# A change to a kernel

A Trainium2 kernel in raw Bass. Each change is traced through the code before it is run; then its result is given, and at the end why.

## The inputs

From the reference program:

~~~python
kernel_name = 'mk_gnn_preln_d4_gnn_r32_c1ab6c'
~~~

The reference program's inputs, by name, type and shape:

~~~text
x: float32 [3125, 128]
src: int32 [103125]
dst: int32 [103125]
edge_type_8: int32 [103125]
L0_gnn_W_root: float32 [128, 128]
L0_gnn_W_rel: float32 [128, 128]
L0_gnn_b_rel: float32 [128]
L0_gnn_gamma: float32 [128]
L0_gnn_beta: float32 [128]
L1_gnn_W_self0: float32 [128, 128]
L1_gnn_W_neigh0: float32 [128, 128]
L1_gnn_b0: float32 [128]
L1_gnn_W_self1: float32 [128, 128]
L1_gnn_W_neigh1: float32 [128, 128]
L1_gnn_b1: float32 [128]
L2_gnn_W_src: float32 [128, 128]
L2_gnn_b_src: float32 [128]
L2_gnn_W_dst: float32 [128, 128]
L2_gnn_b_dst: float32 [128]
L2_gnn_att: float32 [8, 16]
L2_gnn_bias_out: float32 [128]
L2_gnn_ln_gamma: float32 [128]
L2_gnn_ln_beta: float32 [128]
L3_gnn_w1: float32 [8, 128, 128]
L3_gnn_sl1: float32 [128, 128]
L3_gnn_b1: float32 [128]
L3_gnn_w2: float32 [8, 128, 128]
L3_gnn_sl2: float32 [128, 128]
L3_gnn_b2: float32 [128]
~~~

## The kernel

This version passes the check below. Parts that the changes do not touch are left out, as marked.

~~~python
from contextlib import ExitStack
import concourse.bass as bass
from concourse import mybir
F32 = mybir.dt.float32
I32 = mybir.dt.int32
F16 = mybir.dt.float16
B16 = mybir.dt.bfloat16
ALU = mybir.AluOpType
ACT = mybir.ActivationFunctionType
AX = mybir.AxisListType
ENG = mybir.EngineType
P = 128
N = 3125
E = 103125
NT = -(-N // P)
NP = NT * P
# ... lines 17 to 40 left out
HI = NT
WD = 4
CELLS = HI * WD
KT = 7
STEPS_OF = 19
SLOTS = STEPS_OF + 1
EPOCHS = 84
MOMENTS_FROM, VARIANCE_AT, ROOT_AT, SHIFT_AT, RELU_FROM = 16, 42, 44, 48, 54
STEPS = EPOCHS * STEPS_OF
QUARTER = STEPS // 4
GROUP = 4
WINDOWS = EPOCHS // GROUP
SPANNED = GROUP * STEPS_OF + 1
CHUNK = 112
# ... lines 55 to 57 left out
assert (WINDOWS - 1) * GROUP * STEPS_OF - (ET - 1) >= CHUNK and RELU_FROM + NT <= EPOCHS
assert EPOCHS % GROUP == 0 and STEPS % 4 == 0 and STEPS >= ET + BLOCKS - 1 and KT * P >= BLOCKS
assert BLOCKS * WD >= N and SLOTS % 4 == 0 and SLOTS // 4 * CELLS <= 512
# ... lines 61 to 64 left out
    def after(self, *marks):
        if self.n:
            self.eng.wait_ge(self.sem, self.n)
        for sem, n in marks:
            self.eng.wait_ge(sem, n)
        return self.eng
    def need(self, *marks):
        for sem, n in marks:
            self.eng.wait_ge(sem, n)
        return self.eng
    def did(self, ins):
        ins.then_inc(self.sem, 1)
        self.n += 1
        return (self.sem, self.n)
# ... lines 79 to 83 left out
    def did(self, ins):
        ins.then_inc(self.sem, 16)
        self.n += 16
        return (self.sem, self.n)
    def now(self):
        return (self.sem, self.n)
def build(nc, a, out):
    with ExitStack() as ctx:
# ... lines 92 to 95 left out
        V = Lane(nc.vector, sem("s_dve"))
        A = Lane(nc.scalar, sem("s_act"))
        T = Lane(nc.tensor, sem("s_pe"))
        G = Lane(nc.gpsimd, sem("s_pool"))
# ... lines 100 to 113 left out
        B1T = trio[:, NP:2 * NP]
        B1 = B1T.rearrange("p (t d) -> p t d", d=P)
# ... lines 116 to 127 left out
        below = {n: sb("tiles_" + n, [P, PAIRS]) for n in ("begun", "ended")}
# ... lines 129 to 135 left out
        zeros = sb("zeros", [P, 512], F16)
# ... lines 137 to 150 left out
        sums = ctx.enter_context(nc.psum_tensor("sums", [P, BANKS * 512], F32))
# ... lines 152 to 155 left out
        adj = dram("adj", [P, (KT * P + SPANNED) * CELLS])
        xs_t, xd_t = dram("xs_t", [NP, RW]), dram("xd_t", [W, RW])
        rel_t = [dram(f"rel_table{j}", [R * NP, P]) for j in (0, 1)]
        rel_tile = dram("rel_tile", [KT * P, P], F16)
        seg_tile = dram("seg_tile", [KT * P, SEG])
        piece_t = dram("piece_t", [HEADS, ET, 4])
        scale_t = dram("scale_t", [PW, HEADS])
        s_in = Dma(sem("s_in"))
        s_x = Dma(sem("s_x"))
        s_par = Dma(sem("s_par"))
        mz = V.did(V.after().memset(X[:, NT - 1, :], 0.0))
        V.did(V.after().memset(srcs[:, ET:ET + U], 0))
        V.did(V.after().memset(rel[:, ET:ET + U], 0.0))
        V.did(V.after().memset(relidx[:, ET:ET + U], 0))
        d0z = V.did(V.after().memset(d0[:, ET:ET + U + 1], 0))
        V.did(V.after().memset(zeros[:, :], 0.0))
        onz = V.did(V.after().memset(ones[:, :], 1.0))
        dense = ExitStack()
        def tmp(stack, name, shape, dt=F32):
            return stack.enter_context(nc.sbuf_tensor(name, shape, dt))
        ground = ExitStack()
        arena = tmp(ground, "chunk_and_window", [P, CHUNK * CELLS])
# ... lines 178 to 184 stand in the diff
        twice = invdeg[:, (4 + 2 * KT) * P:(4 + 3 * KT) * P].rearrange("p (k e) -> p k e", e=P)
        seg = HT[:, 0:KT * 3 * P].rearrange("p (k a e) -> p k a e", k=KT, a=3)
        epochrow = tmp(dense, "epochrow", [1, WINDOWS, 16], I32)
        windowrow = tmp(dense, "windowrow", [1, WINDOWS], I32)
        early = ExitStack()
        srow = arena[:, 0:KT * P].bitcast(I32).rearrange("p (k e) -> p k e", e=P)
        lower = arena[:, KT * P:KT * P + KT * ET // 2].bitcast(B16)
        past = arena[:, 3720:3720 + KT * STEPS // 2].bitcast(B16).rearrange("p (k s) -> p k s", s=STEPS)
        iota_si = arena[:, 3720 + KT * STEPS // 2:3720 + KT * STEPS // 2 + STEPS].bitcast(I32)
        drow = tmp(early, "dst_rows", [P, KT, P], I32)
        dlast = tmp(early, "dst_last", [P, ET], I32)
        hi_i = tmp(early, "hi_i", [P, 2, KT, P], I32)
        digits = tmp(early, "digits", [P, 4, KT, P], B16)
        at_tile = past
        ones16 = tmp(early, "ones16", [P, P], B16)
        iota_s = tmp(early, "iota_s", [P, STEPS], F16)
        ts = tmp(early, "step_tile", [P, STEPS], F16)
        iota_ci = tmp(early, "iota_ci", [P, CELLS], I32)
        pid_i = tmp(early, "pid_i", [P, KT], I32)
# ... lines 204 to 210 stand in the diff
        nc.sync.wait_ge(*d0z)
        s_tabin, s_dlast = Dma(sem("s_tabin")), Dma(sem("s_dst_last"))
        s_dlast.did(nc.sync.dma_start(dlast[:, :], a["dst_last"].to_broadcast([P, ET])))
        s_tabin.did(nc.sync.dma_start(srow[:, :, :], a["src_rows"]))
        s_tabin.did(nc.sync.dma_start(drow[:, :, :], a["dst_rows"]))
        s_tabin.did(nc.sync.dma_start(twice.bitcast(I32), a["next_rows"]))
        nc.sync.wait_ge(*mz)
        s_x.did(nc.sync.dma_start(X[:, 0:NT - 1, :], a["x"][0:(NT - 1) * P, :].rearrange("(t p) d -> p t d", p=P)))
        s_x.did(nc.sync.dma_start(X[0:LAST, NT - 1, :], a["x"][(NT - 1) * P:N, :]))
        raw = {"L1_s0": a["L1_gnn_W_self0"], "L1_n0": a["L1_gnn_W_neigh0"],
               "L1_s1": a["L1_gnn_W_self1"], "L1_n1": a["L1_gnn_W_neigh1"]}
        wraw = {n: invdeg[:, j * P:(j + 1) * P] for j, n in enumerate(raw)}
        for n, src in raw.items():
            s_par.did(nc.sync.dma_start(wraw[n], src))
        for dst, k in ((Wt["L0_rel"], "L0_gnn_W_rel"), (Wt["L0_root"], "L0_gnn_W_root"),
                       (w_sd[:, 0:P], "L2_gnn_W_src"), (w_sd[:, RW:RW + P], "L2_gnn_W_dst"),
# ... lines 227 to 232 left out
        s_par.did(nc.sync.dma_start(bfull["L2_att"][:, :],
                                    a["L2_gnn_att"].rearrange("h (a c) -> a (h c)", a=1).to_broadcast([P, P])))
        for dst, k in ((bfull["L1_b0"], "L1_gnn_b0"), (bfull["L1_b1"], "L1_gnn_b1"),
                       (b_sd[:, 0:P], "L2_gnn_b_src"), (b_sd[:, RW:RW + P], "L2_gnn_b_dst"),
                       (bfull["L2_bias_out"], "L2_gnn_bias_out"), (bfull["L2_ln_gamma"], "L2_gnn_ln_gamma"),
                       (bfull["L2_ln_beta"], "L2_gnn_ln_beta")):
            s_par.did(nc.sync.dma_start(dst[:, :], a[k].rearrange("(a d) -> a d", a=1).to_broadcast([P, P])))
        s_in.did(nc.sync.dma_start(srcs[:, 0:ET], a["src_col"]))
        s_in.did(nc.sync.dma_start(relidx[:, 0:ET], a["type_col"]))
        s_in.did(nc.sync.dma_start(rel[:, 0:ET].bitcast(I32), a["dst_col"]))
        s_in.did(nc.sync.dma_start(d0[:, 0:ET], a["dst_first"].to_broadcast([P, ET])))
        s_in.did(nc.sync.dma_start(pieced[:, :], a["piece_col"]))
        pio = G.did(G.after().iota(pid_i[:, :], pattern=[[P, KT]], base=0, channel_multiplier=1))
        sio = G.did(G.after().iota(iota_si[:, :], pattern=[[1, STEPS]], base=0, channel_multiplier=0))
        io = G.did(G.after().iota(iota_i[:, :], pattern=[[1, P]], base=0, channel_multiplier=0))
        cio = G.did(G.after().iota(iota_ci[:, :], pattern=[[1, CELLS]], base=1, channel_multiplier=0))
        G.did(G.after().memset(ident[:, :], 0.0))
        idn = G.did(G.after().affine_select(out=ident[:, :], in_=ident[:, :], compare_op=ALU.not_equal, fill=1.0,
                                            base=0, pattern=[[-1, P]], channel_multiplier=1))
        paired = G.did(G.after().iota(pairrow[:, :, :], pattern=[[U, IT + 1], [1, 16]], base=0, channel_multiplier=0))
# ... lines 253 to 259 stand in the diff
        V.did(V.after().memset(ones16[:, :], 1.0))
        V.after(s_dlast.now())
        for g in range(KT):
            m = V.did(nc.vector.tensor_scalar(lower[:, g * ET:(g + 1) * ET], dlast[:, :], first_d[:, g:g + 1], 0.0,
                                              ALU.is_lt, ALU.add, accum_out=starts[:, g:g + 1]))
        V.did(V.after().scalar_tensor_tensor(out=starts[:, :], in0=starts[:, :], scalar=float(ET - 1), in1=pid[:, :],
                                             op0=ALU.min, op1=ALU.add))
        V.after(ios)
        for g in range(KT):
            m = V.did(nc.vector.tensor_scalar(past[:, g, :], iota_s[:, :], starts[:, g:g + 1], None, ALU.is_ge))
        T.need(m)
        for j in range(4):
            for g in range(KT):
                counted = nc.tensor.matmul(pb[j][:, 0:QUARTER], ones16[:, :], past[:, g, j * QUARTER:(j + 1) * QUARTER],
                                           start=(g == 0), stop=(g == KT - 1))
        counted = T.did(counted)
        def quarters(t):
# ... lines 277 to 279 left out
        A.did(A.after(hs).activation(digits[:, 1], hi_i[:, 0], ACT.Copy))
        A.did(A.after().activation(digits[:, 3], hi_i[:, 1], ACT.Copy, scale=float(P)))
        V.did(V.after().scalar_tensor_tensor(out=digits[:, 0], in0=hi_i[:, 0], scalar=-float(P), in1=srow[:, :, :],
                                             op0=ALU.mult, op1=ALU.add))
        dg = V.did(V.after().scalar_tensor_tensor(out=digits[:, 2], in0=hi_i[:, 1], scalar=-float(P), in1=drow[:, :, :],
                                                  op0=ALU.mult, op1=ALU.add))
        V.did(V.after(counted).tensor_scalar(quarters(bs[:, :]), bank[:, 0:4, 0:QUARTER], -1.0, None, ALU.add))
        bsd = V.now()
        V.did(V.after().tensor_tensor(ts[:, :], iota_s[:, :], bs[:, :], ALU.subtract))
# ... lines 289 to 295 left out
        G.did(G.after().tensor_tensor(seg[:, :, 1, 1:P], dstf[:, :, 1:P], dstf[:, :, 0:P - 1], ALU.subtract))
        G.did(G.after().tensor_scalar(seg[:, :, 0, :], seg[:, :, 1, :], 1.0, -BIG, ALU.min, ALU.mult))
        G.did(G.after().tensor_scalar(seg[:, :, 1, :], seg[:, :, 1, :], 1.0, -1.0, ALU.min, ALU.mult))
# ... lines 299 to 301 left out
        G.did(G.after().tensor_tensor(twice, twice, dstf, ALU.subtract))
        G.did(G.after().tensor_scalar(twice, twice, 1.0, 1.0, ALU.min, ALU.add))
        relled = G.did(G.after().tensor_tensor(relf, dstf[:, :, :],
                                               dstf[:, :, 0:1].to_broadcast([P, KT, P]), ALU.subtract))
        s_seg = Dma(sem("s_segments"))
        nc.sync.wait_ge(*relled)
        s_seg.did(nc.sync.dma_start(rel_tile.rearrange("(k p) e -> p k e", p=P), relf))
        s_seg.did(nc.sync.dma_start(seg_tile[:, 3 * P:SEG].rearrange("(k p) s -> p k s", p=P), twice))
        s_seg.did(nc.sync.dma_start(seg_tile[:, 0:3 * P].rearrange("(k p) s -> p k s", p=P),
                                    seg[:, :, :, :].rearrange("p k a e -> p k (a e)")))
        T.need(m, A.now(), dg)
        for b, terms in ((4, (0,)), (0, (1,))):
            for j in range(4):
                for k in range(KT):
                    m = nc.tensor.matmul(pb[b + j][:, 0:QUARTER], digits[:, terms[0], k, :],
                                         at_tile[:, k, j * QUARTER:(j + 1) * QUARTER],
                                         start=(k == 0), stop=(k == KT - 1))
            looked = T.did(m)
            if b == 4:
# ... lines 321 to 326 stand in the diff
                for q in (2, 3):
                    m = nc.tensor.matmul(pb[4 + j][:, 0:QUARTER], digits[:, q, k, :],
                                         at_tile[:, k, j * QUARTER:(j + 1) * QUARTER],
                                         start=(k == 0 and q == 2), stop=(k == KT - 1 and q == 3))
        dsts = T.did(m)
        bs0 = bs[0:1, :].rearrange("p (e k) -> p e k", k=STEPS_OF)
        jr = rels[0:1, :].rearrange("p (e k) -> p e k", k=STEPS_OF)
        step = steprow[0:1, :, 0:STEPS_OF]
        V.did(V.after().tensor_copy(b0[:, :], bs0[:, :, 0]))
        V.did(V.after().tensor_tensor(jr, bs0, b0[:, :].unsqueeze(2).to_broadcast([1, EPOCHS, STEPS_OF]), ALU.subtract))
        V.did(V.after().tensor_scalar(step, jr, float(SLOTS // 4), None, ALU.is_ge))
        for q in (2, 3):
            V.did(V.after().scalar_tensor_tensor(out=step, in0=jr, scalar=float(q * SLOTS // 4), in1=step,
                                                 op0=ALU.is_ge, op1=ALU.add))
        V.did(V.after().tensor_scalar(jr, jr, float(CELLS), None, ALU.mult))
        V.did(V.after().scalar_tensor_tensor(out=step, in0=step, scalar=float(512 - SLOTS // 4 * CELLS), in1=jr,
                                             op0=ALU.mult, op1=ALU.add))
        b0w = b0[:, :].rearrange("p (w g) -> p w g", g=GROUP)
        V.did(V.after().tensor_scalar(b0[:, :], b0[:, :], float(CELLS), None, ALU.mult))
        V.did(V.after().tensor_copy(windowrow[:, :], b0w[:, :, 0]))
        V.did(V.after().tensor_tensor(epochrow[0:1, :, 0:GROUP], b0w,
                                      b0w[:, :, 0:1].to_broadcast([1, WINDOWS, GROUP]), ALU.subtract))
# ... lines 349 to 356 stand in the diff
        V.did(V.after().scalar_tensor_tensor(out=inside, in0=rels, scalar=float(WD), in1=inside,
                                             op0=ALU.is_lt, op1=ALU.mult))
        V.did(V.after(looked).scalar_tensor_tensor(out=quarters(rels), in0=bank[:, 0:4, 0:QUARTER], scalar=float(WD),
                                                   in1=quarters(rels), op0=ALU.mult, op1=ALU.add))
        celled = V.did(V.after().scalar_tensor_tensor(out=cells[:, :, :].rearrange("p e k -> p (e k)"), in0=rels,
                                                      scalar=1.0, in1=inside, op0=ALU.add, op1=ALU.mult))
        T.need(idn, s_par.now(), celled)
        for j, n in enumerate(raw):
            tw = T.did(nc.tensor.transpose(pb[4][:, j * P:(j + 1) * P], wraw[n], ident[:, :]))
        A.need(tw)
        for j, n in enumerate(raw):
            A.did(nc.scalar.activation(Wt[n][:, :], pb[4][:, j * P:(j + 1) * P], ACT.Copy))
        wt_ready = A.now()
        last_evac = {b: wt_ready for b in (4, 5, 6, 7)}
        rot = [0]
        def groups(per_bank=4):
# ... lines 373 to 398 left out
        def to(dst, view, func=ACT.Copy):
# ... lines 400 to 407 left out
        def plus_row(dst, row, then=None):
            def evac(ps, tiles, m):
                V.after(m)
                w = row.shape[1]
                rb = row[:, :].unsqueeze(1).to_broadcast([P, len(tiles), w])
# ... lines 413 to 428 left out
        def rows_variance(lo, hi):
            (me, se), (mo, so) = ((halves_of[:, lo:hi, j], halves_of[:, lo:hi, j + 1]) for j in (1, 4))
            twice_mean, diff, var = (st[n][:, lo:hi] for n in ("sum", "diff", "var"))
            V.did(V.after().tensor_tensor(diff, me, mo, ALU.subtract))
            V.did(nc.vector.tensor_tensor(var, se, so, ALU.add))
            V.did(nc.vector.tensor_tensor(twice_mean, me, mo, ALU.add))
            V.did(V.after().scalar_tensor_tensor(out=diff, in0=diff, scalar=P / 4.0, in1=diff, op0=ALU.mult, op1=ALU.mult))
            V.did(V.after().tensor_tensor(var, var, diff, ALU.add))
            return V.did(V.after().tensor_scalar(var, var, 1.0 / P, EPS, ALU.mult, ALU.add))
        def rows_shift(lo, hi, *marks):
            V.did(V.after(*marks).reciprocal(st["rstd"][:, lo:hi], st["sd"][:, lo:hi]))
            return V.did(V.after().scalar_tensor_tensor(out=st["shift"][:, lo:hi], in0=st["sum"][:, lo:hi], scalar=-0.5,
                                                        in1=st["rstd"][:, lo:hi], op0=ALU.mult, op1=ALU.mult))
# ... lines 442 to 450 left out
        def turn_tiles(tiles, m, on_vector=True):
# ... lines 452 to 459 left out
            else:
                A.need(m)
                last_evac[b] = A.did(nc.scalar.activation(cols_of(HT, tiles), pb[b][:, 0:len(tiles) * P], ACT.Copy))
# ... lines 463 to 476 left out
        def zeros_into_banks(start, stop):
            for j in range(BANKS):
                w = 1 if stop else 512
                m = nc.tensor.matmul(pb[j][:, 0:w], zeros[:, 0:P], zeros[:, 0:w], start=start, stop=stop)
# ... lines 481 to 484 left out
        def sum_in_banks(table, index, ready, at_close):
            hots0, summed0 = cnt[hots_n], cnt[summed_n]
            got0 = {s: cnt[s] for s in (*s_row, *s_odd)}
            def gather_rows_of_tiles():
                nc.gpsimd.wait_ge(*tabled)
                nc.gpsimd.wait_ge(*ready)
                for t in range(ET):
                    nc.gpsimd.wait_ge(summed_n, summed0 + max(0, t - 2 * U + 1))
                    nc.gpsimd.indirect_dma_start(
                        slot(t), None, table[:, :],
                        bass.IndirectOffsetOnAxis(ap=index[:, t:t + 1], axis=0)).then_inc(slot_sem(t), 16)
            def compare_rounds():
                nc.vector.wait_ge(summed_n, summed0)
                for i in range(IT):
                    if i > 1:
                        nc.vector.wait_ge(summed_n, summed0 + (i - 1) * U)
                    for k in range(U):
                        t = i * U + k
                        made = nc.vector.tensor_scalar(round_hots(i)[:, k, :], iota[:, :], rel[:, t:t + 1], None,
                                                       ALU.is_equal)
                    made.then_inc(hots_n, 1)
            def places(i):
                return nc.values_load_multi_w_load_instructions(
                    offrow[0:1, i, 0:U], engines=(ENG.PE,), min_val=0, max_val=BANKS * 512 - P,
                    skip_runtime_bounds_check_because="clamped on the chip")[1]
            def add_tiles():
                nc.tensor.wait_ge(*placed)
                place = places(0)
                for i in range(IT):
                    nc.tensor.wait_ge(hots_n, hots0 + i + 1)
                    for k in range(U):
                        t = i * U + k
                        nc.tensor.wait_ge(slot_sem(t), got0[slot_sem(t)] + 16 * (t // (2 * U) + 1))
                        nc.tensor.matmul(sums[:, bass.ds(place[k], P)], slot(t), round_hots(i)[:, k, :],
                                         start=False, stop=False).then_inc(summed_n, 1)
                        if t in LAST_TILE:
                            j = LAST_TILE.index(t)
                            closed = T.did(nc.tensor.matmul(pb[j][:, 0:1], zeros[:, 0:P], zeros[:, 0:1],
                                                            start=False, stop=True))
                            at_close(j, closed, (summed_n, summed0 + t + 1))
                    if i < IT - 1:
                        place = places(i + 1)
# ... lines 527 to 539 left out
        def fold_bank(j, dst, relu=False, **bias):
            lo, own = j * STRIDE, P if j else 0
            end = STRIDE if j < BANKS - 1 else 512
            plain = ACT.Identity if bias else ACT.Copy
            m = A.did(nc.scalar.activation(dst[:, lo + own:lo + end], pb[j][:, own:end], ACT.Relu if relu else plain, **bias))
            if j < BANKS - 1:
                m = A.did(nc.scalar.activation(dst[:, lo + STRIDE:lo + 512], pb[j][:, STRIDE:512], plain, **bias))
            if j:
                head = dst[:, lo:lo + P]
                m = V.did(V.after(m).tensor_tensor(head, head, pb[j][:, 0:P], ALU.add))
                if relu:
                    m = V.did(V.after().tensor_scalar(head, head, 0.0, None, ALU.max))
            return m
        def tiles_of_bank(j):
            return list(range(3 * j, 3 * j + 3 if j < BANKS - 1 else NT))
        def turn_bank(j, src, folded, add):
            T.need(folded[j])
            tiles = tiles_of_bank(j)
            for i, t in enumerate(tiles):
                m = T.did(nc.tensor.transpose(pb[j][:, i * P:(i + 1) * P], src[:, t * P:(t + 1) * P], ident[:, :]))
            last_evac[j] = add(pb[j][:, 0:len(tiles) * P], tiles, m)
# ... lines 561 to 570 stand in the diff
        ehot_n, estep_n, ebuilt_n, eout_n = sem("s_epoch_hots"), sem("s_epoch_steps"), sem("s_epoch_built"), sem("s_epoch_out")
        s_adj = sem("s_adj_stored")
        root_n = sem("s_first_root")
        s_held = [Dma(sem("s_chunk0")), Dma(sem("s_chunk1"))]
# ... lines 575 to 581 stand in the diff
                if e == MOMENTS_FROM:
                    V.need(s_x.now())
                if e > 1:
# ... lines 585 to 593 stand in the diff
                if e == VARIANCE_AT:
# ... lines 595 to 626 stand in the diff
            for w in range(WINDOWS):
                at = nc.values_load_multi_w_load_instructions(
                    epochrow[0:1, w, 0:GROUP], engines=(ENG.Activation,), min_val=0,
                    max_val=(SPANNED - SLOTS) * CELLS, skip_runtime_bounds_check_because="made on the chip from counts")[1]
                if w == 0:
                    nc.scalar.wait_ge(*relled)
                elif w == 1:
                    nc.scalar.wait_ge(*wiped[1])
                elif w:
                    nc.scalar.wait_ge(s_adj, 16 * (w - 1))
                for g in range(GROUP):
                    e = w * GROUP + g
                    if e == 1:
                        nc.scalar.wait_ge(*wiped[0])
                    nc.scalar.wait_ge(ebuilt_n, e + 1)
                    if e:
                        nc.scalar.wait_ge(eout_n, e)
                    nc.scalar.activation(
                        filled[w % 2][:, bass.ds(at[g], SLOTS * CELLS)].rearrange("p (a c) -> p a c", a=4),
                        bank[:, (e % 2) * 4:(e % 2) * 4 + 4, 0:SLOTS // 4 * CELLS], ACT.Copy).then_inc(eout_n, 1)
                    if e == ROOT_AT:
                        A.need(first_norm["variance"])
                        nc.scalar.activation(st["sd"][:, :], st["var"][:, :], ACT.Sqrt).then_inc(root_n, 1)
                    if e == RELU_FROM:
                        A.need(first_norm["shift"])
                    if RELU_FROM <= e < RELU_FROM + NT:
                        first_norm["rows"] = relu_tiles([e - RELU_FROM])
        def store_windows():
            nc.sync.wait_ge(*stepped)
            for w in range(WINDOWS):
                first = nc.sync.value_load(windowrow[0:1, w:w + 1], min_val=0, max_val=KT * P * CELLS)
                if w == WINDOWS - 1:
                    nc.sync.wait_ge(s_adj, 16 * w)
                    nc.sync.wait_ge(ebuilt_n, GROUP * w + 1)
                    load_chunk(0, 1)
# ... lines 662 to 668 stand in the diff
            s_held[b].did(nc.sync.dma_start(held[b][:, :, :, :].rearrange("p b h w -> p (b h w)"),
                                            adj[:, c * CHUNK * CELLS:(c + 1) * CHUNK * CELLS]))
        compare_epochs()
        count_edges()
        move_out()
        store_windows()
        T.need((ebuilt_n, EPOCHS), (eout_n, EPOCHS))
        A.need((eout_n, EPOCHS))
        V.need((estep_n, EPOCHS), (eout_n, EPOCHS))
        build.close()
        dense.close()
        dense = ExitStack()
        AT = tmp(dense, "sumsT", [P, NP])
        held[0] = tmp(dense, "adj_chunk", [P, CHUNK, HI, WD])
        dsum = B1T[:, NP - DST:NP].rearrange("p (b w) -> p b w", w=WD)
        nc.sync.wait_ge(s_adj, 16 * WINDOWS)
        nc.sync.wait_ge(eout_n, EPOCHS)
        nc.sync.wait_ge(ehot_n, EPOCHS)
        nc.sync.wait_ge(ebuilt_n, EPOCHS)
        A.need(s_seg.now())
        def aggregate(order, first, tables, drained, evict, beside=None, after=None):
            for n, c in enumerate(order):
                b = (first + n) % 2
# ... lines 692 to 706 left out
        def keep(c, ps, m):
            A.need(m)
            return A.did(nc.scalar.activation(dst_of(AT, c), ps, ACT.Copy))
        def keep_mean(c, ps, m):
            V.need(m)
            return V.did(nc.vector.tensor_tensor(dst_of(AT, c), ps, dst_of(invdeg, c), ALU.mult))
        part = B1T[:, 0:CHUNK // 2 * 12 * WD].rearrange("p (b h w) -> p b h w", h=12, w=WD)
        def degrees(c, b):
# ... lines 715 to 724 left out
            t = T.did(nc.tensor.matmul(pb[2][:, 0:DST], ones[:, :], B1T[:, NP - DST:NP],
# ... lines 726 to 738 left out
        def index_work():
            nc.vector.wait_ge(*s_in.now())
            V.did(V.after().scalar_tensor_tensor(out=relidx[:, 0:ET], in0=srcs[:, 0:ET], scalar=float(R),
                                                 in1=relidx[:, 0:ET], op0=ALU.mult, op1=ALU.add))
            V.did(V.after().tensor_tensor(rel[:, 0:ET], rel[:, 0:ET].bitcast(I32), d0[:, 0:ET], ALU.subtract))
            V.did(V.after().tensor_copy(d0row[0:1, :, 0:U], d0[0:1, 0:ET + U].rearrange("p (i k) -> p i k", k=U)))
            place, firsts = offrow[0:1, :, 0:U], d0row[0:1, :, 0:U]
            V.did(V.after(paired).scalar_tensor_tensor(out=pairrow[0:1, :, 0:U], in0=pairrow[0:1, :, 0:U], scalar=1.0,
                                                       in1=firsts, op0=ALU.mult, op1=ALU.add))
            places_of(place, firsts)
# ... lines 749 to 751 left out
            V.did(V.after().tensor_scalar(pieceidx[:, :], pieceidx[:, :], float(PAIRS), None, ALU.mult))
            V.did(V.after().scalar_tensor_tensor(out=pieceidx[:, :], in0=pieced[:, :], scalar=-float(P * PAIRS - 1),
                                                 in1=pieceidx[:, :], op0=ALU.mult, op1=ALU.add))
            V.did(V.after(numbered, s_last.now()).tensor_copy(paircol[:, :], pair_i))
            for part in (w_sd[:, 0:RW], w_sd[:, RW:2 * RW], b_sd[:, 0:RW], b_sd[:, RW:2 * RW]):
                V.did(V.after(s_par.now()).tensor_tensor(attw[:, :], part[:, 0:P], bfull["L2_att"][:, :], ALU.mult))
                V.did(V.after().tensor_reduce(part[:, P:RW], attw[:, :].rearrange("p (h c) -> p h c", c=HD), AX.X, ALU.add))
                V.did(V.after().tensor_scalar(part[:, P:RW], part[:, P:RW], 0.2, None, ALU.mult))
            t = edge_of["begun"].bitcast(I32)
            V.did(V.after().tensor_tensor(edge_of["ended"], edge_of["ended"].bitcast(I32), t, ALU.add))
            V.did(V.after().tensor_tensor(edge_of["begun"], t, d0[:, 0:ET], ALU.add))
        def places_of(place, firsts):
            V.did(V.after().tensor_scalar(place, firsts, float(STRIDE), None, ALU.is_ge))
            for j in range(2, BANKS):
                V.did(V.after().scalar_tensor_tensor(out=place, in0=firsts, scalar=float(j * STRIDE),
                                                     in1=place, op0=ALU.is_ge, op1=ALU.add))
            V.did(V.after().scalar_tensor_tensor(out=place, in0=place, scalar=float(P),
                                                 in1=firsts, op0=ALU.mult, op1=ALU.add))
            return V.did(V.after().tensor_scalar(place, place, float(BANKS * 512 - P), None, ALU.min))
        def count_tiles(n, g):
            compare = ALU.is_le if n == "begun" else ALU.is_lt
            V.did(V.after().tensor_tensor(under, edge_of[n].unsqueeze(1).to_broadcast([P, 3, ET]),
                                          paircol[:, 3 * g:3 * g + 3].unsqueeze(2).to_broadcast([P, 3, ET]), compare))
            V.did(V.after().tensor_reduce(below[n][:, 3 * g:3 * g + 3], under, AX.X, ALU.add))
        def while_first(n):
            if n == 0:
                index_work()
            elif n < 6:
                count_tiles("begun", 2 * n - 2)
                count_tiles("begun", 2 * n - 1)
        def while_second(n):
            if n == 0:
                count_tiles("begun", 10)
# ... lines 785 to 789 left out
        for c in range(NCH):
# ... lines 791 to 796 left out
            last_evac[b] = A.did(nc.scalar.activation(B1T[:, s], pb[b][:, 0:CH], ACT.Identity,
                                                      bias=bcol["L0_b_rel"][:, 0:1]))
            V.need(last_evac[b])
            V.did(nc.vector.bn_stats(bn_chunks[:, c, :], B1T[:, c * CH:min((c + 1) * CH, N)]))
# ... lines 801 to 805 left out
        V.did(V.after().tensor_tensor(bn["scale"][:, :], bn["rstd"][:, :], bcol["L0_gamma"][:, :], ALU.mult))
        V.did(V.after().scalar_tensor_tensor(out=bn["shift"][:, :], in0=mean, scalar=-1.0, in1=bn["scale"][:, :],
                                             op0=ALU.mult, op1=ALU.mult))
# ... lines 809 to 812 left out
        for b, tiles in groups():
            m = A.did(nc.scalar.activation(cols_of(HT, tiles), cols_of(B1T, tiles), ACT.Relu, bias=bn["shift"][:, 0:1],
# ... lines 815 to 828 left out
        edge_of = {"begun": B1T[:, 0:ET], "ended": B1T[:, ET:2 * ET]}
        under = B1T[:, 2 * ET:2 * ET + 3 * ET // 2].bitcast(B16).rearrange("p (g t) -> p g t", g=3)
        pair_i = B1T[:, NP - PAIRS:NP].bitcast(I32)
        G.need(h)
        G.did(G.after().iota(edge_of["begun"].bitcast(I32), pattern=[[1, ET]], base=0, channel_multiplier=0))
# ... lines 834 to 836 left out
        for lo, n in ((0, P), (P, P), (2 * P, PW * HEADS // P - 2 * P)):
# ... lines 838 to 841 left out
        s_last.did(nc.sync.dma_start(edge_of["ended"].bitcast(I32), a["dst_last"].to_broadcast([P, ET])))
# ... lines 843 to 867 left out
        V.did(V.after(T.now()).tensor_tensor(X[:, :, :], X[:, :, :],
                                             bfull["L1_b1"][:, :].unsqueeze(1).to_broadcast([P, NT, P]), ALU.add))
# ... lines 870 to 889 left out
        dense.close()
# ... lines 891 to 898 left out
        relrow = tmp(attend, "rel_rows", [1, 3, U * P // 2], F16)
        onerow = tmp(attend, "one_row", [1, P], F16)
# ... lines 901 to 946 left out
        V.did(V.after().tensor_tensor(pairnode[:, :], paircol[:, :], below["begun"][:, :], ALU.subtract))
# ... lines 948 to 950 left out
        V.did(V.after().tensor_tensor(whole[:, :], below["begun"][:, :], below["ended"][:, :], ALU.subtract))
        V.did(V.after().tensor_scalar(whole[:, :], whole[:, :], 1.0, None, ALU.is_equal))
        V.did(V.after(t).tensor_scalar(pairrel[:, :], pb[2][:, 0:PAIRS], float(LASTFIRST), None, ALU.min))
        V.did(V.after().tensor_tensor(pairrel[:, :], pairnode[:, :], pairrel[:, :], ALU.subtract))
        V.did(V.after().scalar_tensor_tensor(out=pairrel[:, :], in0=pairrel[:, :], scalar=1.0, in1=whole[:, :],
                                             op0=ALU.add, op1=ALU.mult))
        V.did(V.after().tensor_scalar(pairrel[:, :], pairrel[:, :], 1.0, None, ALU.subtract))
# ... lines 958 to 961 left out
        s_pd.did(nc.sync.dma_start(pd, a["piece_dst"].to_broadcast([HEADS, PIECES + 2])))
        A.after(T.now(), V.now())
        A.did(nc.scalar.activation(onerow[:, :], ones[0:1, :], ACT.Copy))
        A.did(nc.scalar.activation(heads[:, :, :], ident[0:U, 0:U].unsqueeze(1).to_broadcast([U, HEADS, U]), ACT.Copy))
        A.did(nc.scalar.activation(pb[0][:, 512 - P:512], bfull["L2_att"][:, :], ACT.Copy))
# ... lines 967 to 971 left out
        def rel_columns(r):
            n = min(KEPT, IT - r) * U
            return nc.scalar.activation(pb[0][:, 0:n], rel[:, r * U:r * U + n], ACT.Copy)
        reled = A.did(rel_columns(0))
        tables_stored = s_tab.now()
        wiped = V.did(V.after(T.now()).memset(pairs, 0.0))
# ... lines 978 to 989 left out
        def gather_round_rows():
            nc.gpsimd.wait_ge(*tables_stored)
            for r in range(IT):
                if r >= RING:
                    nc.gpsimd.wait_ge(msg_n, r - RING + 1)
                for c, (lo, hi) in enumerate(PARTS):
                    for k in range(lo, hi):
                        t = r * U + k
                        nc.gpsimd.indirect_dma_start(
                            rows[r % RING][:, k * RW:(k + 1) * RW], None, xs_t[:, :],
                            bass.IndirectOffsetOnAxis(ap=srcs[:, t:t + 1], axis=0)).then_inc(s_rows[r % RING][c], 16)
        def load_round(r):
            first = nc.values_load_multi_w_load_instructions(
                d0row[0:1, r, 0:U], engines=(ENG.SP,), min_val=0, max_val=N,
                skip_runtime_bounds_check_because="a tile's first node, padded to N at most")[1]
# ... lines 1005 to 1010 left out
            for k in range(U):
                nc.sync.dma_start(win[r % 2][:, k * RW:(k + 1) * RW], xd_t[bass.ds(first[k], P), :]).then_inc(s_win[r % 2], 16)
# ... lines 1013 to 1063 left out
        def add_edges():
            T.need(reled, wiped)
# ... lines 1066 to 1112 left out
        def positive_part(r, c):
# ... lines 1114 to 1119 left out
            nc.scalar.activation(line[:, :].rearrange("p (h k) -> p k h", k=U)[:, lo:hi, :], ev[:, :, P:RW], ACT.Copy)
            nc.scalar.activation(rl[:, c, 0:(hi - lo) * P].rearrange("p (k d) -> p k d", d=P), ev[:, :, 0:P],
                                 ACT.Relu, scale=0.8).then_inc(rl_n, 1)
        def put_sums(r, c, at):
# ... lines 1124 to 1126 left out
            for k in range(lo, hi):
                if r or k:
                    nc.scalar.wait_ge(out_n, r * U + k)
                nc.scalar.activation(pairs[:, bass.ds(at[k], P)], pb[6 + q % 2][:, (k - lo) * P:(k - lo + 1) * P],
                                     ACT.Copy).then_inc(out_n, 1)
        def move_rounds():
            A.need(wiped)
            positive_part(0, 0)
            positive_part(0, 1)
            for r in range(IT + 1):
                if r:
                    at = nc.values_load_multi_w_load_instructions(
                        pairrow[0:1, r - 1, 0:U], engines=(ENG.Activation,), min_val=0, max_val=PW - P,
                        skip_runtime_bounds_check_because="made on the chip from the tiles' first nodes")[1]
                if r < IT:
                    nc.scalar.wait_ge(flag_n, r + 1)
                    nc.scalar.activation(firsts[:, :], pb[5][0:KH, 0:P], ACT.Copy).then_inc(first_n, 1)
# ... lines 1144 to 1170 left out
        def logits_part(r, c):
# ... lines 1172 to 1178 left out
            nc.vector.tensor_tensor(lv.rearrange("p (k d) -> p k d", d=P), lv.rearrange("p (k d) -> p k d", d=P),
                                    attps.unsqueeze(1).to_broadcast([P, hi - lo, P]), ALU.mult).then_inc(mul_n, 1)
# ... lines 1181 to 1183 left out
        def messages(r):
            nc.vector.wait_ge(bt_n, r + 1)
            av = pb[4][:, P:P + KH].rearrange("p (h k) -> p k h", k=U).unsqueeze(3).to_broadcast([P, U, HEADS, HD])
            nc.vector.tensor_tensor(msg.rearrange("p (k h c) -> p k h c", h=HEADS, c=HD),
                                    rows[r % RING].rearrange("p (k d) -> p k d", d=RW)[:, :, 0:P]
                                    .rearrange("p k (h c) -> p k h c", c=HD),
                                    av, ALU.mult).then_inc(msg_n, 1)
        def softmax_of_round(r):
# ... lines 1192 to 1203 left out
            nc.vector.tensor_tensor(ex[:, :], logitsT, top[:, :], ALU.subtract).then_inc(z_n, 1)
# ... lines 1205 to 1207 left out
            nc.vector.tensor_tensor(hot[r % 2].rearrange("p (k d) -> p k d", d=P),
                                    iota[:, :].unsqueeze(1).to_broadcast([P, U, P]),
                                    pb[0][:, r % KEPT * U:(r % KEPT + 1) * U].unsqueeze(2).to_broadcast([P, U, P]),
# ... lines 1211 to 1214 left out
            nc.vector.tensor_tensor(ex[:, :], ex[:, :], times, ALU.mult).then_inc(scan_n, 1)
            nc.vector.wait_ge(scan_n, done + 3)
            nc.vector.tensor_tensor_scan(den[:, :], keeps, ex[:, :], 0.0, ALU.mult, ALU.add).then_inc(scan_n, 1)
# ... lines 1218 to 1224 left out
            nc.vector.tensor_tensor(alpha[:, :], ex[:, :], alpha[:, :], ALU.mult).then_inc(alpha_n, 1)
            if r + 2 < IT:
                turned_hots(r + 2, 3)
        def weigh_rounds():
# ... lines 1229 to 1232 left out
            V.did(V.after().tensor_tensor(H[:, :, :], H[:, :, :],
                                          bfull["L2_bias_out"][:, :].unsqueeze(1).to_broadcast([P, NT, P]), ALU.add))
# ... lines 1235 to 1238 left out
            V.did(V.after().tensor_scalar(begins, keeps, 1.0, BIG, ALU.subtract, ALU.mult))
            V.did(V.after().tensor_scalar(finishes, finishes, 1.0, BIG, ALU.subtract, ALU.mult))
            V.did(V.after().memset(single, 1.0))
            odd = [v.rearrange("h (t s) -> h t s", s=2)[:, :, 1] for v in (single, keeps)]
            V.did(V.after().tensor_tensor(odd[0], odd[0], odd[1], ALU.subtract))
# ... lines 1244 to 1279 left out
        for g in range(0, PAIRS, 4):
# ... lines 1281 to 1287 left out
            praw_in[b] = A.did(nc.scalar.activation(praw[:, g:g + len(js), :].rearrange("p j d -> p (j d)"),
                                                    pb[b][:, 0:len(js) * P], ACT.Copy))
# ... lines 1290 to 1292 left out
        m = V.did(V.after().tensor_tensor(local, local, peak, ALU.subtract))
        m = A.did(A.after(m).activation(local, local, ACT.Exp))
        V.did(V.after().memset(padded[:, PIECES:PT * P], 1.0))
        V.did(V.after(m).tensor_tensor(halves(share), halves(local), piece[:, :, 2:4], ALU.mult))
        V.did(V.after().memset(totals[:, PIECES:PT * P], 1.0))
        V.did(V.after().tensor_tensor(weight, share, single, ALU.mult))
        V.did(V.after().tensor_tensor_scan(total, keeps, weight, 0.0, ALU.mult, ALU.add))
# ... lines 1300 to 1308 left out
        m = V.did(V.after().tensor_tensor(ppart[:, :], ppart[:, :], pb[4][:, 0:KH], ALU.mult))
# ... lines 1310 to 1312 left out
        for j in range(PT):
            s_put.did(nc.gpsimd.indirect_dma_start(
                scale_t[:, :], bass.IndirectOffsetOnAxis(ap=pieceidx[:, j:j + 1], axis=0),
# ... lines 1316 to 1319 left out
        V.did(V.after((relcol_n, (IT - 1) // KEPT)).tensor_scalar(d0[:, 0:ET], d0[:, 0:ET], float(LASTFIRST), 0.0, ALU.subtract, ALU.max))
# ... lines 1321 to 1326 left out
        for g, n in ((0, 3), (3, 8), (11, 11), (22, 11)):
            pv = praw[:, g:g + n, :].rearrange("p j (h c) -> p (j h) c", c=HD)
            sv = scale[:, g:g + n, :].rearrange("p j h -> p (j h)").unsqueeze(2).to_broadcast([P, n * HEADS, HD])
            m = V.did(V.need(s_scale.now(), turned_in).tensor_tensor(pv, pv, sv, ALU.mult))
            place = nc.values_load_multi_w_load_instructions(
                pairoff[0:1, g:g + n], engines=(ENG.PE,), min_val=0, max_val=BANKS * 512 - P,
                skip_runtime_bounds_check_because="clamped on the chip")[1]
            T.need(m)
            for j in range(n):
                nc.tensor.matmul(sums[:, bass.ds(place[j], P)], praw[:, g + j, :], phot[:, g + j, :],
# ... lines 1337 to 1357 left out
        def gamma_and_beta(tiles, normed):
            hv = H[:, tiles[0]:tiles[-1] + 1, :]
            gamma, beta = (bfull[n][:, :].unsqueeze(1).to_broadcast([P, len(tiles), P])
                           for n in ("L2_ln_gamma", "L2_ln_beta"))
            m = V.did(V.need(normed).tensor_tensor(hv, hv, gamma, ALU.mult))
# ... lines 1363 to 1380 left out
        def scaled_rows(tiles):
            V.after()
            for t in tiles:
                m = V.did(nc.vector.tensor_scalar(H[:, t, :], X[:, t, :], st["rstd"][:, t:t + 1], st["shift"][:, t:t + 1],
                                                  ALU.mult, ALU.add))
# ... lines 1386 to 1412 left out
        def table_rows(t, table, pair):
            sl = t % len(stage)
            for half in (0, 1):
                b = 2 * pair + half
                T.need(last_evac[b])
                m = T.did(nc.tensor.matmul(pb[b][:, :], HT[:, t * P:(t + 1) * P],
                                           wrel[:, 4 * half:4 * half + 4, :].rearrange("d r e -> d (r e)"),
                                           start=True, stop=True))
                dst = stage[sl][:, 4 * half:4 * half + 4, :].rearrange("p r e -> p (r e)")
                if half == 0:
                    A.need(m, s_rt[sl].now())
                    last_evac[b] = ma = A.did(nc.scalar.activation(dst, pb[b][:, :], ACT.Copy))
# ... lines 1425 to 1461 left out
        def last_rows(j, closed, summed):
            A.need(closed, summed)
            V.need(summed)
            ended.append(fold_bank(j, B1T, relu=True, bias=bcol["L3_b2"][:, 0:1]))
            for i in {0: (), BANKS - 1: (j - 1, j)}.get(j, (j - 1,)):
                turn_bank(i, B1T, ended, add_to_x)
# ... lines 1468 to 1474 left out
def kernel(**inputs):
    import numpy as np
    import concourse.bacc as bacc
    from concourse.bass_utils import run_bass_kernel_spmd
    pad = ET * P - E
    src, dst, typ = (np.ascontiguousarray(inputs[n]) for n in ("src", "dst", "edge_type_8"))
    src = np.concatenate([src, np.zeros(pad, src.dtype)])
    typ = np.concatenate([typ, np.zeros(pad, typ.dtype)])
# ... lines 1483 to 1503 left out
    build(nc, aps, out)
    r = run_bass_kernel_spmd(nc, [{"in_" + n: v for n, v in arrays.items()}], core_ids=[0])
    return r.results[0]["out"]
~~~

## The check

Each version is built for the chip and then run in the instruction-level simulator with its race detector on. The run must end, and the outputs must be finite and agree with the reference within bounds. A version can fail by a data race, a semaphore race, a deadlock, NaN or inf, wrong values, a read of memory that it has not written, or a refusal by the build. The simulator fills memory that was never written with NaN and refuses most reads of bytes that still belong to an earlier tile. The race detector takes semaphore waits and drains, with what follows from them, as order. Queue order serves between TensorE's matmuls and transposes, except in the row-tile case below; on another engine it does not order a compute instruction's write after an earlier compute instruction's read, whatever the distance. It also counts as data races, when nothing orders them, two engines on one PSUM bank and 32-partition quadrant, reads included; two matmuls from different row tiles of one tiling mode into one bank and quadrant; and two Pool instructions in which different Q7 cores both read or both write the same 16 partitions, the cores being counted from each operand's start partition. A wait on an engine's compute instruction covers its earlier compute instructions. Most reads of SBUF or PSUM bytes last written under another tensor's name are refused, padding included.

## Change 1, to the kernel above

~~~diff
--- before.py
+++ after.py
@@ -178,7 +178,7 @@
         los = tmp(dense, "edge_lo", [P, EPOCHS, STEPS_OF], F16)
         cells = tmp(dense, "edge_cell", [P, EPOCHS, STEPS_OF], F16)
         iota_lo = tmp(dense, "iota_lo", [P, P, STEPS_OF], F16)
-        iota_cell = tmp(dense, "iota_cell", [P, CELLS], F16)
+        iota_cell = tmp(dense, "iota_cell", [P, CELLS, STEPS_OF], F16)
         steprow = tmp(dense, "steprow", [1, EPOCHS, 32], I32)
         dstf = invdeg[:, 4 * P:(4 + KT) * P].rearrange("p (k e) -> p k e", e=P)
         relf = invdeg[:, (4 + KT) * P:(4 + 2 * KT) * P].bitcast(F16)[:, 0:KT * P].rearrange("p (k e) -> p k e", e=P)
@@ -204,7 +204,7 @@
         pid = tmp(early, "pid", [P, KT])
         first_d = tmp(early, "block_first", [P, KT])
         starts = tmp(early, "block_starts", [P, KT])
-        bs = tmp(early, "step_block", [P, STEPS])
+        bs = B1T[:, 0:STEPS]
         rels = iota_si[:, :].bitcast(F32)
         inside = lower[:, 0:2 * STEPS].bitcast(F32)
         b0 = tmp(early, "epoch_block", [1, EPOCHS])
@@ -253,7 +253,7 @@
         G.did(G.after().iota(pieceidx[:, :], pattern=[[P, PT]], base=0, channel_multiplier=1))
         ios = A.did(A.after(sio).activation(iota_s[:, :], iota_si[:, :], ACT.Copy))
         iof = A.did(A.after(io).activation(iota[:, :], iota_i[:, :], ACT.Copy))
-        A.did(A.after(cio).activation(iota_cell[:, :], iota_ci[:, :], ACT.Copy))
+        A.need(cio)
         A.did(A.after().activation(iota_lo[:, :, :], iota[:, :].unsqueeze(2).to_broadcast([P, P, STEPS_OF]), ACT.Copy))
         V.did(V.after(pio).tensor_copy(pid[:, :], pid_i[:, :]))
         V.did(V.after().tensor_scalar(first_d[:, :], pid[:, :], float(WD), None, ALU.mult))
@@ -321,6 +321,8 @@
                 lod = A.did(A.after(looked).activation(los[:, :, :].rearrange("p e k -> p (e k)")
                                                        .rearrange("p (j c) -> p j c", c=QUARTER),
                                                        bank[:, 4:8, 0:QUARTER], ACT.Copy))
+        cells_numbered = A.did(nc.scalar.activation(iota_cell[:, :, :],
+                                                    iota_ci[:, :].unsqueeze(2).to_broadcast([P, CELLS, STEPS_OF]), ACT.Copy))
         T.need(lod)
         for j in range(4):
             for k in range(KT):
@@ -349,8 +351,13 @@
         carry = steprow[0:1, :, STEPS_OF:STEPS_OF + 1].rearrange("p (w g) k -> p w (g k)", g=GROUP)
         V.did(V.after().tensor_copy(carry[:, :, 1:GROUP], epochrow[0:1, :, 1:GROUP]))
         V.did(V.after().memset(carry[:, 0:1, 0:1], 0))
-        stepped = V.did(V.after().tensor_tensor(carry[:, 1:WINDOWS, 0], b0w[:, 1:WINDOWS, 0], b0w[:, 0:WINDOWS - 1, 0],
-                                                ALU.subtract))
+        V.did(V.after().tensor_tensor(carry[:, 1:WINDOWS, 0], b0w[:, 1:WINDOWS, 0], b0w[:, 0:WINDOWS - 1, 0],
+                                      ALU.subtract))
+        begun, carried = jr[:, 1:EPOCHS, 0], steprow[0:1, 1:EPOCHS, STEPS_OF]
+        V.did(V.after().tensor_tensor(begun, bs0[:, 1:EPOCHS, 0], bs0[:, 0:EPOCHS - 1, STEPS_OF - 1], ALU.subtract))
+        V.did(V.after().scalar_tensor_tensor(out=jr[:, 1:EPOCHS, 1], in0=carried, scalar=-float(SPANNED * CELLS), in1=begun,
+                                             op0=ALU.add, op1=ALU.mult))
+        stepped = V.did(V.after().tensor_tensor(carried, carried, jr[:, 1:EPOCHS, 1], ALU.subtract))
         V.did(V.after(dsts).scalar_tensor_tensor(out=quarters(rels), in0=quarters(bs[:, :]), scalar=-float(WD),
                                                  in1=bank[:, 4:8, 0:QUARTER], op0=ALU.mult, op1=ALU.add))
         V.did(V.after().tensor_scalar(inside, rels, 0.0, None, ALU.is_ge))
@@ -561,10 +568,10 @@
             return tiles
         early.close()
         build = ExitStack()
-        filled = [tmp(build, "adj_window", [P, SPANNED * CELLS]), arena[:, 0:SPANNED * CELLS]]
+        filled = [tmp(build, "adj_window", [P, (SPANNED + 1) * CELLS]), arena[:, 0:(SPANNED + 1) * CELLS]]
         LO, CELL = P * STEPS_OF // 2, STEPS_OF * CELLS // 2
         hot_lo = [t[:, 0:LO].bitcast(F16).rearrange("p (l k) -> p l k", k=STEPS_OF) for t in (B1T, HT)]
-        hot_cell = [B1T[:, LO + j * CELL:LO + (j + 1) * CELL].bitcast(F16).rearrange("p (k c) -> p k c", c=CELLS)
+        hot_cell = [B1T[:, LO + j * CELL:LO + (j + 1) * CELL].bitcast(F16).rearrange("p (c k) -> p c k", k=STEPS_OF)
                     for j in (0, 1)]
         G.need(V.now(), T.now(), A.now())
         wiped = [G.did(nc.gpsimd.memset(filled[j][:, SLOTS * CELLS * (1 - j):], 0.0)) for j in (0, 1)]
@@ -575,7 +582,7 @@
         held = [None, arena[:, :].rearrange("p (b h w) -> p b h w", h=HI, w=WD)]
         first_norm = {}
         def compare_epochs():
-            V.after()
+            V.after(cells_numbered)
             for e in range(EPOCHS):
                 if e == 1:
                     V.need(s_seg.now())
@@ -585,9 +592,8 @@
                     nc.vector.wait_ge(estep_n, e - 1)
                 nc.vector.tensor_tensor(hot_lo[e % 2][:, :, :], iota_lo[:, :, :],
                                         los[:, e, :].unsqueeze(1).to_broadcast([P, P, STEPS_OF]), ALU.is_equal)
-                nc.vector.tensor_tensor(hot_cell[e % 2][:, :, :],
-                                        iota_cell[:, :].unsqueeze(1).to_broadcast([P, STEPS_OF, CELLS]),
-                                        cells[:, e, :].unsqueeze(2).to_broadcast([P, STEPS_OF, CELLS]),
+                nc.vector.tensor_tensor(hot_cell[e % 2][:, :, :], iota_cell[:, :, :],
+                                        cells[:, e, :].unsqueeze(1).to_broadcast([P, CELLS, STEPS_OF]),
                                         ALU.is_equal).then_inc(ehot_n, 1)
                 if MOMENTS_FROM <= e < MOMENTS_FROM + NT:
                     tile_moments(X, [e - MOMENTS_FROM])
@@ -595,32 +601,38 @@
                     first_norm["variance"] = rows_variance(0, NT)
                 if e == SHIFT_AT:
                     first_norm["shift"] = rows_shift(0, NT, (root_n, 1))
+        def places_of_epoch(e):
+            place = nc.values_load_multi_w_load_instructions(
+                steprow[0:1, e, 0:SLOTS], engines=(ENG.PE,), min_val=0, max_val=SPANNED * CELLS,
+                skip_runtime_bounds_check_because="made on the chip from counts")[1]
+            return [nc.s_assert_within(v, 0, 2048 - CELLS, skip_runtime_bounds_check_because="made on the chip")
+                    for v in place[:STEPS_OF]] + [place[STEPS_OF]]
         def count_edges():
             T.need(stepped, A.now())
+            place = places_of_epoch(0)
             for e in range(EPOCHS):
                 half = sums[:, (e % 2) * 2048:(e % 2 + 1) * 2048]
-                place = nc.values_load_multi_w_load_instructions(
-                    steprow[0:1, e, 0:SLOTS], engines=(ENG.PE,), min_val=0, max_val=(SPANNED - 1) * CELLS,
-                    skip_runtime_bounds_check_because="made on the chip from counts")[1]
-                place = [nc.s_assert_within(v, 0, 2048 - CELLS, skip_runtime_bounds_check_because="made on the chip")
-                         for v in place[:STEPS_OF]] + [place[STEPS_OF]]
                 if e > 1:
                     nc.tensor.wait_ge(eout_n, e - 1)
                 for j in range(4):
-                    nc.tensor.matmul(half[:, j * 512:j * 512 + SLOTS // 4 * CELLS], zeros[:, 0:P],
-                                     zeros[:, 0:SLOTS // 4 * CELLS], start=True, stop=False)
+                    nc.tensor.matmul(half[:, j * 512 + 511:(j + 1) * 512], zeros[:, 0:P], zeros[:, 0:1], start=True, stop=False)
                 nc.tensor.wait_ge(ehot_n, e + 1)
                 for k in range(STEPS_OF):
-                    m = nc.tensor.matmul(half[:, bass.ds(place[k], CELLS)], hot_lo[e % 2][:, :, k], hot_cell[e % 2][:, k, :],
+                    m = nc.tensor.matmul(half[:, bass.ds(place[k], CELLS)], hot_lo[e % 2][:, :, k], hot_cell[e % 2][:, :, k],
                                          start=False, stop=False)
                 m.then_inc(estep_n, 1)
+                carried = place[STEPS_OF]
+                if e + 1 < EPOCHS:
+                    place = places_of_epoch(e + 1)
                 if e:
                     nc.tensor.wait_ge(eout_n, e)
+                    if e == 1:
+                        T.need(*wiped)
                     nc.tensor.matmul(half[:, 0:CELLS], ident[:, :],
-                                     filled[(e - 1) // GROUP % 2][:, bass.ds(place[STEPS_OF], CELLS)],
+                                     filled[(e - 1) // GROUP % 2][:, bass.ds(carried, CELLS)],
                                      start=False, stop=False)
                 for j in range(4):
-                    m = nc.tensor.matmul(half[:, j * 512:j * 512 + 1], zeros[:, 0:P], zeros[:, 0:1], start=False, stop=True)
+                    m = nc.tensor.matmul(half[:, j * 512 + 511:(j + 1) * 512], zeros[:, 0:P], zeros[:, 0:1], start=False, stop=True)
                 m.then_inc(ebuilt_n, 1)
         def move_out():
             A.need(stepped)
@@ -662,7 +674,7 @@
                 nc.sync.wait_ge(eout_n, GROUP * (w + 1))
                 if w:
                     nc.sync.wait_ge(s_adj, 16 * w)
-                nc.sync.dma_start(adj[:, bass.ds(first, SPANNED * CELLS)], filled[w % 2][:, :]).then_inc(s_adj, 16)
+                nc.sync.dma_start(adj[:, bass.ds(first, SPANNED * CELLS)], filled[w % 2][:, 0:SPANNED * CELLS]).then_inc(s_adj, 16)
         def load_chunk(c, b, *marks):
             for mark in marks:
                 nc.sync.wait_ge(*mark)
~~~

### Trace

1. Hunks in order:
   - `iota_cell` becomes `[P, CELLS, STEPS_OF]`.
   - `bs` moves into `B1T[:, 0:STEPS]`.
   - The ACT copy into `iota_cell` becomes a wait on `cio`; the copy itself moves after `lod` and is named `cells_numbered`.
   - `stepped` moves after three added VectorE instructions on `jr` and `steprow[..., STEPS_OF]`.
   - `filled` grows to 78 slots, and `hot_cell` is viewed `(c k)`.
   - `compare_epochs` waits on `cells_numbered`, and the cell comparison is transposed.
   - `count_edges` preloads the places, clears each bank through column 511 only, and waits on `wiped`.
   - The store uses `0:SPANNED * CELLS`.

2. Sizes. HI = 25, so CELLS = 100. SLOTS = 20, SPANNED = 77, STEPS = 1596, QUARTER = 399 and NP = 3200. `iota_cell` takes 3800 bytes instead of 200 and `filled[0]` 400 more, while `early` gives back 6384 for `bs`. The full total cannot be formed from the printed lines. `arena` has 11200 columns, so 7800 fit.

3. Does `bs` in B1T collide with `hot_lo[0]` (columns 0:1216) or `hot_cell` (1216:3116)? Every printed reader of `bs` is on VectorE, and `V.after(cells_numbered)` waits for the whole VectorE count before the first comparison. B1T and `bs` share one tensor, so no foreign name is read. Lines 289 to 295 are left out; nothing printed uses B1T in that phase. No collision appears.

4. Who writes `iota_cell` before its reader? The ACT copy reads `iota_ci` behind `A.need(cio)`, and VectorE waits on `cells_numbered`. That copy also finishes before `early`'s bytes are wiped, since the Pool engine takes `G.need(V.now(), T.now(), A.now())`. Closed by those two waits.

5. The carry arithmetic. `starts` is a nondecreasing count plus the block number, so starts are distinct and `bs` rises by 0 or 1 per step. `begun` is therefore 0 or 1. With 1, `carried - (carried - 7700)` gives 7700; with 0 the column is unchanged. `jr` is overwritten only after `step` has read it, and `rels` is rewritten later behind `V.after`. PE waits on the new `stepped`, the last of the chain. The values are integers exact in fp32, and the bound 7700 equals the new `max_val`.

6. Is column 7700:7800 zero? `filled[0]` is wiped from 2000 on and `filled[1]` from 0. ACT starts at most at `(77 - 20) * 100` and writes 2000 columns, ending at 7700, so the pad stays zero. PE reads it first at e = 1, after `T.need(*wiped)`. Columns 0:2000 come from epoch 0 behind `eout_n >= 1`. At e = 4 the carry still comes from `filled[0]`, at e = 5 from `filled[1]`. ACT cannot refill `filled[0]` before earlier carries finish, because it waits on `ebuilt_n`. Ordered.

7. Do the hot buffers and places keep their order? `hot_cell[e % 2]` is rewritten only after `estep_n >= e - 1`, which follows the nineteenth step matmul. The loads for e + 1 come after those step matmuls are issued; `carried` is saved beforehand. `hot_cell[:, :, k]` has dims 128 by 100, a step of 19 fp16 elements, a legal moving operand. At e = 83 no further places are read.

8. The accumulation bits. The new start is `half[:, j * 512 + 511:(j + 1) * 512]`, one column. The Trainium skill's PSUM page says that a `first_mm` matmul clears bits over the whole 2 KiB bank and the quadrants written, but leaves the data of unwritten columns alone. The first step on a slot therefore overwrites and later steps add. Step 0 of each epoch always addresses slot 0, so the carry adds correctly. The places reach at most 18 * 100 + 36 = 1836, and none touches column 511.

9. What does the mover read? `bank[:, (e % 2) * 4:(e % 2) * 4 + 4, 0:SLOTS // 4 * CELLS]` takes columns 0:500 of four banks, all 20 slots, for every epoch. The removed start matmul wrote exactly 0:500 with zeros. The new one writes only 511. Which instruction writes the slots that no step addresses?

10. Epoch 0 by hand. ET = 806 tiles and 782 blocks spread over about 1587 steps, so nineteen steps reach about ten blocks: slots 0 to 9, in banks 0 and 1. Even in the extreme, nineteen steps reach slots 0 to 18, so slot 19 (bank 3, columns 400:500) is never addressed in an epoch. That holds on any input.

11. Were those columns written earlier? The printed matmuls into banks 0 to 3 are `counted` and `looked`, each into `pb[j][:, 0:QUARTER]`, columns 0:399. The weight transposes fill only bank 4. `zeros_into_banks` can write 512 columns, but it is a helper shown as a definition, and no call before epoch 0 is printed. So at epoch 0 columns 400:500 of bank 3 have never been written on the printed lines. At e = 1, banks 5 to 7 likewise hold only 0:399 from the lookups.

12. Does the stray data reach the result? Within the adjacency, the next epoch starts at the last block or the one after it and overwrites the stray slots; the carry reads a valid slot or the zero pad. Blocks 782 and 783 get real steps with empty cells, because the padded starts begin at 1587. Columns stored past the last step lie beyond block 784, outside the seven 112-block chunks. So values would probably be right if the stray read were tolerated.

13. It is not tolerated under the stated check: the ACT copy at e = 0 reads never-written PSUM, filled with NaN, and carries it into `filled[0]`. Clearing bits writes no data, and the matmuls on column 511 do not touch 400:500. No wait changes this, so it holds on every schedule.

14. Weighing. Waits, carry, pad and views hold on the printed lines. The fault met first should be epoch 0's move-out reading columns 400:500 of bank 3, which lost their only printed writer with the 500-column start matmul. The forecast is a read of unwritten memory, the same bytes showing as NaN if noticed that way. The doubt left is an earlier full-bank write in unprinted lines, or a check that looks only at outputs.

Verdict before the run: it reads memory that it has not written, or goes out of bounds (chance of passing: 27 in 100).

### Result

The version read memory that it had not written, or went out of bounds.

~~~text
RuntimeError: Attempt to read data for psum tensor sums (id: 1) accessed memory that's partially uninitialized
~~~

## Trying a fix

Step 13, with steps 9 to 11, found this fault: psum tensor `sums` is "partially uninitialized" because ACT moves columns 0:500 of each bank, while `counted` and `looked` fill 0:399 and the new start writes only 511. The message prints no column; its id 1 only identifies the tensor.

~~~diff
--- before.py
+++ after.py
@@ -610,4 +610,7 @@
         def count_edges():
             T.need(stepped, A.now())
+            for j in range(8):
+                nc.tensor.matmul(pb[j][:, 0:SLOTS // 4 * CELLS], zeros[:, 0:P], zeros[:, 0:SLOTS // 4 * CELLS],
+                                 start=True, stop=True)
             place = places_of_epoch(0)
             for e in range(EPOCHS):
~~~

Eight matmuls write columns 0:500 of all banks once, before epoch 0; PE has by then waited for `celled` and ACT, so earlier readers are finished. Each epoch's one-column start still clears the bits. Slots no step reaches hold zeros or finite old sums, which later epochs overwrite and the zero pad keeps out of the carry. No space is added. The main risk is a second fault in the new carry or in left-out lines. Chance of passing: 86 in 100.

The patched version passed the check.

The run confirms that one data write of columns 0:500 in the eight banks before epoch 0 is enough for the check; the patched version was not run on a chip. The patch cures the fault, adds no wait and gives up nothing of the per-epoch one-column clear. "which later epochs overwrite" is false for stray slots past the last block: no later epoch reaches them, and they lie beyond the 784 blocks that the chunks read.

## Why change 1 failed

By the Trainium skill's PSUM page, `first_mm` clears the written bits of the whole bank but leaves the data of columns that the matmul does not write. Before the change, each epoch's start matmul wrote zeros over all the columns that the move-out reads, so a slot that no step addressed still held data from that epoch.

On a chip the same columns would hold leftovers. Whether they could reach the output was not run. An inherited NaN would stay NaN in its cell, yet the stray cells are overwritten or lie outside the chunks read, so harm is unclear.

The trace in hindsight. The forecast was right, by the real cause. Steps 9 to 11 and 13 decided it.

Step 1 has `stepped` move after the three added VectorE instructions, but it is the third of them, as step 5 says. A detail of step 13 is also off: it has the NaN carried into `filled[0]`, while the run stopped at the read itself. Step 11 rested on left-out lines, since a call of `zeros_into_banks` before epoch 0 could have stood there; the message settles that some of the read bytes were unwritten. Step 10's count of about ten blocks per epoch is an estimate, but slot 19 being out of reach does not depend on it. Step 12's claim that stray slots do no harm to the values gains support from the patched version, which from epoch 2 on leaves them stale and still passes. Step 14's doubt about a check that looks only at outputs is settled by the message: the read itself is refused.

To carry over. When a PSUM-clearing start matmul is narrowed to a few columns, list every column the later evacuation reads and find a data write for each before the first evacuation of each bank; clearing `has_written` bits writes no data. Where that write is made only once, show as well that old data in a column which a later round does not write cannot reach the result.
